# A change to a kernel

A Trainium2 kernel in raw Bass. Each change is traced through the code before it is run; then its result is given, and at the end why.

## The inputs

From the reference program:

~~~python
kernel_name = 'mk_gnn_preln_d4_gnn_r32_43f6e4'
~~~

The reference program's inputs, by name, type and shape:

~~~text
x: float32 [1250, 128]
src: int32 [21250]
dst: int32 [21250]
edge_attr_16: float32 [21250, 16]
edge_weight1: float32 [21250, 1]
L0_gnn_batch_num: int32 [8]
L0_gnn_W1: float32 [128, 128]
L0_gnn_W2: float32 [128, 128]
L0_gnn_Wo: float32 [128, 128]
L0_gnn_Wn: float32 [128, 128]
L0_gnn_gamma: float32 [128]
L0_gnn_beta: float32 [128]
L1_gnn_W_w: float32 [128, 128]
L1_gnn_W_b: float32 [128]
L1_gnn_a_w: float32 [4, 64]
L1_gnn_a_b: float32 [4]
L2_gnn_weights: float32 [5, 128, 256]
L2_gnn_atts: float32 [5, 2, 256]
L2_gnn_biases: float32 [5, 128]
L2_gnn_edge_ws: float32 [5, 256, 16]
L2_gnn_edge_bs: float32 [5, 256]
L3_gnn_W_in: float32 [128, 128]
L3_gnn_b_in: float32 [128]
L3_gnn_W1: float32 [128, 256]
L3_gnn_b1: float32 [256]
L3_gnn_W2: float32 [256, 128]
L3_gnn_b2: float32 [128]
L3_gnn_clearance: float32 [1]
~~~

## The kernel

This version passes the check below. Parts that the changes do not touch are left out, as marked.

~~~python
from contextlib import ExitStack
import concourse.bass as bass
from concourse import mybir
F32 = mybir.dt.float32
BF16 = mybir.dt.bfloat16
F16 = mybir.dt.float16
I32 = mybir.dt.int32
ALU = mybir.AluOpType
ACT = mybir.ActivationFunctionType
AX_X = mybir.AxisListType.X
P = 128
BIG = 1.0e30
NA = 17
# ... lines 14 to 19 stand in the diff
    def __init__(self, eng, done, start=0):
        self.eng, self.done, self.start, self.n = eng, done, start, 0
    def step(self, ins):
        self.n += 1
        ins.then_inc(self.done, 1)
        self.eng.wait_ge(self.done, self.start + self.n)
class Lot:
    def __init__(self, area):
        self.area, self.at = area, 0
    def take(self, shape, dt=F32):
        n = 1
        for k in shape[1:]:
            n *= k
        size = mybir.dt.size(dt) * n
        view = self.area[0:shape[0], self.at // 2:(self.at + size) // 2].bitcast(dt)
        self.at += -(-size // 32) * 32
        assert self.at <= 2 * self.area.shape[1]
        names = "abcd"[:len(shape) - 1]
        return view.rearrange(f"p ({' '.join(names)}) -> p {' '.join(names)}", **dict(zip(names, shape[1:])))
class Graph:
    pass
class Stage:
# ... lines 42 to 44 left out
    def sem(self, name):
        self.used += 1
        return self.held.enter_context(self.nc.semaphore(name, num=self.first + self.used - 1))
# ... lines 48 to 55 left out
def graph_kernel(nc, a, out):
    N, D = a["x"].shape
    E = a["src"].shape[0]
    T = -(-N // P)
    LAST = N - (T - 1) * P
    NP = T * P
    EA = E + N
    UP = 125
    UE, UN = E // UP, N // UP
    UC = UE + UN
    assert UP * UE == E and UP * UN == N and UC % 10 == 0
    USED = (EA + T * (P - 1)) // P
    CH = -(-USED // RING) * RING
    G = 2
    GC = 96
    NCH = G * GC
# ... lines 72 to 77 left out
    AT = H2 * NA
    ATT0 = 5 * 512
    table = nc.dram_tensor("node_rows", [NP, HF2], F32).ap()
    table1 = nc.dram_tensor("node_rows_narrow", [NP, D], F32).ap()
    sorted_d = nc.dram_tensor("sorted_edges", [NCH * P, REC], F32).ap()
    ctx = ExitStack()
    with ctx:
        def sb(name, shape, dt=F32):
            return ctx.enter_context(nc.sbuf_tensor(name, shape, dt))
        ps = ctx.enter_context(nc.psum_tensor("ps", [P, 4096], F32))
        lane = sb("lane", [P, P])
        lane16 = sb("lane16", [P, P], BF16)
        part = sb("part", [P, 1])
        ident = sb("ident", [P, P])
        ident16 = sb("ident16", [P, P], F16)
        identb = sb("identb", [P, P], BF16)
# ... lines 94 to 97 left out
        tens = sb("tens", [P, 10])
        nodeid = sb("nodeid", [P, NP], F16)
        chunkid = sb("chunkid", [P, NCH])
        x = sb("x_sb", [P, T, D])
        h = sb("h_sb", [P, T, D])
        hT = sb("hT", [P, NP])
        wide = sb("wide", [P, T, HF2])
# ... lines 105 to 112 stand in the diff
        ring = sb("ring", [P, RING, HF2])
        slot_idx = sb("slot_idx", [P, RING], I32)
        scratch = sb("scratch", [P, 3600])
        carry_in = sb("carry_in", [4, 2, NCH])
# ... lines 117 to 119 left out
        logits = sb("logits", [P, NCH, 4])
        attr_part = sb("attr_part", [P, NCH, L * H2])
        w0 = logits[:].rearrange("p c h -> p (c h)")[:, 0:4 * D].rearrange("p (n d) -> p n d", n=4)
# ... lines 123 to 130 left out
        cols = sb("cols", [P, 8])
        g = Graph()
        g.nc, g.a, g.out, g.N, g.D, g.T = nc, a, out, N, D, T
        g.LAST, g.NP, g.E, g.EA, g.UP, g.UE = LAST, NP, E, EA, UP, UE
        g.UN, g.UC, g.CH, g.G, g.GC, g.NCH = UN, UC, CH, G, GC, NCH
        g.H1, g.F1, g.H2, g.F2, g.L, g.HF2 = H1, F1, H2, F2, L, HF2
        g.HID, g.STEPS, g.DT, g.AT, g.ATT0, g.table = HID, STEPS, DT, AT, ATT0, table
# ... lines 138 to 145 stand in the diff
        g.chunk_rows = sorted_d.rearrange("(c p) k -> p c k", p=P)
        g.got = [ctx.enter_context(nc.semaphore(f"gathered{k}")) for k in range(RING)]
        g.put = [ctx.enter_context(nc.semaphore(f"scattered{k}")) for k in range(2)]
        g.gathered = 0
        g.stage = Stage(nc)
        g.sem = g.stage.sem
        g.scan_a, g.scan_b = h[:].rearrange("p t d -> p (t d)"), hT[:]
# ... lines 153 to 164 left out
def constants(g):
    nc = g.nc
    made, split, xin = g.sem("const_made"), g.sem("const_dve"), g.sem("x_loaded")
    T, LAST, NP = g.T, g.LAST, g.NP
    with nc.Block(name="constants") as block:
        @block.gpsimd
        def _(pool):
            pool.iota(g.lane[:], [[1, P]], base=1, channel_multiplier=0, allow_small_or_imprecise_dtypes=True)
            pool.iota(g.lane16[:], [[1, P]], base=1, channel_multiplier=0, allow_small_or_imprecise_dtypes=True)
            pool.iota(g.part[:], [[0, 1]], base=1, channel_multiplier=1, allow_small_or_imprecise_dtypes=True)
            pool.iota(g.tens[:], [[1, T]], base=0, channel_multiplier=0, allow_small_or_imprecise_dtypes=True)
            pool.iota(g.nodeid[:], [[1, NP]], base=0, channel_multiplier=0, allow_small_or_imprecise_dtypes=True)
# ... lines 177 to 179 left out
        def _(dve):
            dve.memset(g.x[:, T - 1, :], 0.0).then_inc(split, 1)
# ... lines 182 to 184 left out
            for out, op in ((g.ident, ALU.is_equal), (g.ident16, ALU.is_equal), (g.identb, ALU.is_equal),
                            (g.upper, ALU.is_gt), (g.lower, ALU.is_lt)):
                dve.tensor_scalar(out[:], g.lane[:], g.part[:, 0:1], None, op)
        @block.sync
        def _(sp):
            sp.dma_start(g.x[:, 0:T - 1, :], g.a["x"][0:(T - 1) * P, :].rearrange("(t p) d -> p t d", p=P)).then_inc(xin, 16)
            sp.wait_ge(split, 1)
            sp.dma_start(g.x[0:LAST, T - 1, :], g.a["x"][(T - 1) * P:, :]).then_inc(xin, 16)
            sp.wait_ge(xin, 32)
def sort_edges(g):
    nc, a = g.nc, g.a
    UP, UC, UE, UN, T, NCH = g.UP, g.UC, g.UE, g.UN, g.T, g.NCH
    B = 5
    PAIRS = UC // (2 * B)
    rec, scr = g.rec, g.scratch
    s_in, s_self, s_dve = g.sem("sort_in"), g.sem("sort_self"), g.sem("sort_dve")
    s_hot, s_tr, s_ev = g.sem("sort_onehot"), g.sem("sort_transposed"), g.sem("sort_evacuated")
    s_cnt, s_base, s_look, s_rank = g.sem("sort_counted"), g.sem("sort_base"), g.sem("sort_looked"), g.sem("sort_ranked")
    s_zero, s_pos = g.sem("sort_zeroed"), g.sem("sort_positions")
# ... lines 204 to 210 stand in the diff
        digits_i = sb("digits_i", [P, 4, UC], I32)
        attr_in = sb("attr_in", [P, UE, 16])
        w_in = sb("w_in", [P, UE])
        dst16 = sb("dst16", [P, UC], F16)
        dstf = sb("dstf", [P, UC])
        dhi = sb("dhi", [P, UC, T], BF16)
        hot = sb("hot", [P, 2, B, P], BF16)
        before = sb("before", [P, UC, 2, T], BF16)
        rank = sb("rank", [P, UC])
        eqs = sb("eqs", [P, 2, B, P], BF16)
        pos = sb("pos", [P, UC], I32)
        posf = sb("posf", [P, UC])
        stage = sb("stage", [P, 2, RING, REC])
        stage_i = sb("stage_i", [P, 2, RING], I32)
        nch = sb("nch", [P, 6, T])
        nch_i = sb("nch_i", [P, T], I32)
        tilef = sb("tilef", [P, NCH])
        past = sb("past", [P, NCH, T])
        packed = sb("packed", [P, NCH // RING])
# ... lines 230 to 236 stand in the diff
            def _(sp):
                sp.dma_start(ends_i[0:UP, 1, 0:UE], a["dst"].rearrange("(p c) -> p c", c=UE)).then_inc(s_in, 16)
                sp.dma_start(ends_i[0:UP, 0, 0:UE], a["src"].rearrange("(p c) -> p c", c=UE)).then_inc(s_in, 16)
                sp.dma_start(w_in[0:UP, :], a["edge_weight1"].rearrange("(p c) o -> p (c o)", c=UE)).then_inc(s_in, 16)
                sp.dma_start(attr_in[0:UP], a["edge_attr_16"].rearrange("(p c) k -> p c k", c=UE)).then_inc(s_in, 16)
                sp.wait_ge(s_zero, 1)
                sp.dma_start(g.sorted_d.rearrange("(p c) k -> p (c k)", p=P),
                             rec[:].rearrange("p c k -> p (c k)")).then_inc(s_zero, 16)
                sp.wait_ge(s_zero, 17)
            @block.gpsimd
            def _(pool):
                for side in range(2):
                    last = pool.iota(ends_i[0:UP, side, UE:UC], [[1, UN]], base=0, channel_multiplier=UN)
                last.then_inc(s_self, 1)
                with pool.Fori(0, UC // (2 * RING)) as i:
                    for u in range(2):
                        pool.wait_ge(s_zero, 17)
                        pool.wait_ge(s_stage, 2 * i + u + 1)
                        pool.sem_inc(s_round, 1)
# ... lines 256 to 258 left out
                for u in range(2):
                    pool.wait_ge(s_put[u], 16 * RING * (UC // (2 * RING)))
            @block.vector
            def _(dve):
                c = Chain(dve, s_dve)
                dve.memset(rec[:], 0.0).then_inc(s_zero, 1)
                dve.wait_ge(s_in, 64)
                dve.wait_ge(s_self, 1)
                for side in range(2):
                    dve.tensor_scalar(digits_i[0:UP, 2 * side, :], ends_i[0:UP, side, :], 7, None, ALU.arith_shift_right)
                    last = dve.tensor_scalar(digits_i[0:UP, 2 * side + 1, :], ends_i[0:UP, side, :], P - 1, None, ALU.bitwise_and)
# ... lines 270 to 282 left out
                with dve.Fori(0, PAIRS) as i:
                    for u in range(2):
                        dve.wait_ge(s_cnt, 2 * i + u + 1)
                        dve.tensor_tensor(hot[0:UP, u], g.lane16[0:UP, :].unsqueeze(1).broadcast_to([UP, B, P]),
                                          rec[0:UP, bass.ds((2 * i + u) * B, B), R_DLO].unsqueeze(2).broadcast_to([UP, B, P]),
                                          ALU.is_equal).then_inc(s_hot, 1)
                dve.wait_ge(s_ev, 2 + 2 * PAIRS)
                for t in range(T):
                    last = dve.tensor_tensor_scan(cum[:, :, t], g.ones[:, 0:1].broadcast_to([P, UC]), cnt[:, :, t],
                                                  0.0, ALU.mult, ALU.add)
                last.then_inc(s_base, 1)
# ... lines 294 to 304 left out
                dve.tensor_tensor(before[:, :, 1], cum, before[:, :, 0], ALU.subtract).then_inc(s_base, 1)
# ... lines 306 to 332 left out
            def _(pe):
                pe.sem_inc(s_cnt, 2)
                pe.wait_ge(s_dve, 1)
                with pe.Fori(0, PAIRS) as i:
                    for u in range(2):
                        pe.wait_ge(s_hot, 2 * i + u + 1)
                        pe.wait_ge(s_ev, 2 * i + u + 1)
                        turned = bank[2 + u].bitcast(BF16)
                        for k in range(B):
                            pe.transpose(turned[:, k * P:k * P + UP], hot[0:UP, u, k, :], g.identb[0:UP, 0:UP])
                        for k in range(B):
                            mm = pe.matmul(bank[4 + u][:, k * T:(k + 1) * T], hot[0:UP, u, k, :],
                                           dhi[0:UP, bass.ds((2 * i + u) * B + k, 1), :].rearrange("p o t -> p (o t)"), start=True, stop=True)
                        mm.then_inc(s_cnt, 1)
                pe.wait_ge(s_base, 1)
                pe.wait_ge(s_ev, 2 + 2 * PAIRS)
                pe.matmul(bank[0][:, 0:T], g.upper[:], cum[:, UC - 1, :], start=True, stop=True)
                pe.matmul(bank[1][:, 0:T], g.ones[:], cum[:, UC - 1, :], start=True, stop=True).then_inc(s_look, 1)
                pe.sem_inc(s_rank, 2)
                pe.wait_ge(s_dst16, 1)
                pe.wait_ge(s_base, 2)
                with pe.Fori(0, PAIRS) as i:
                    for u in range(2):
                        pe.wait_ge(s_rank, 2 * i + u + 1)
                        for k in range(B):
# ... lines 358 to 361 left out
                            mm = pe.matmul(bank[2 + 3 * u + k // 4][0:UP, (k % 4) * P:(k % 4) * P + UP],
                                           dst16[0:UP, bass.ds(col, 1)].broadcast_to([UP, UP]), g.ident16[0:UP, 0:UP],
                                           start=True, stop=True)
                        mm.then_inc(s_look, 1)
            @block.scalar
            def _(act):
                act.sem_inc(s_ev, 2)
                act.wait_ge(s_in, 64)
                act.wait_ge(s_self, 1)
                act.copy(dst16[0:UP, :], ends_i[0:UP, 1, :]).then_inc(s_dst16, 1)
                with act.Fori(0, PAIRS) as i:
                    for u in range(2):
                        act.wait_ge(s_cnt, 2 * i + u + 3)
                        turned = bank[2 + u].bitcast(BF16)[:, 0:B * P].rearrange("p (c e) -> p c e", e=P)
                        act.copy(hotT[:, bass.ds((2 * i + u) * B, B), 0:UP], turned[:, :, 0:UP])
                        act.copy(cnt[:, bass.ds((2 * i + u) * B, B), :],
                                 bank[4 + u][:, 0:B * T].rearrange("p (c t) -> p c t", t=T)).then_inc(s_ev, 1)
                act.wait_ge(s_pos, 1)
                for u in range(2):
                    act.copy(stage_i[0:UP, u, :], pos[0:UP, u * RING:(u + 1) * RING])
                    act.copy(stage[0:UP, u], rec[0:UP, u * RING:(u + 1) * RING, :]).then_inc(s_stage, 1)
                with act.Fori(1, UC // (2 * RING)) as i:
                    for u in range(2):
                        act.wait_ge(s_put[u], 16 * RING * i)
                        act.copy(stage_i[0:UP, u, :], pos[0:UP, bass.ds((2 * i + u) * RING, RING)])
                        act.copy(stage[0:UP, u], rec[0:UP, bass.ds((2 * i + u) * RING, RING), :]).then_inc(s_stage, 1)
            weights(g, block, s_pos)
def sorted_views(g):
# ... lines 390 to 402 stand in the diff
    inner = lot.take([P, G, 4])
    near = lot.take([P, 2, NCH])
    with nc.Block(name="views") as block:
        @block.sync
        def _(sp):
            sp.dma_start(rec[:], g.chunk_rows).then_inc(s_rec, 16)
            sp.wait_ge(s_rec, 16)
        @block.vector
        def _(dve):
            c = Chain(dve, s_dve)
            dve.tensor_scalar(ends[:, 0, :], g.part[:, 0:1].broadcast_to([P, 4]), 1.0, None, ALU.is_equal)
            dve.tensor_scalar(ends[:, 1, :], g.part[:, 0:1].broadcast_to([P, 4]), float(P), None, ALU.is_equal)
            dve.wait_ge(s_rec, 16)
            dve.tensor_copy(g.idx[:, 0, :], rec[:, :, R_SRC])
            dve.tensor_scalar(g.unreal[:], rec[:, :, R_REAL], -1.0, BIG, ALU.add, ALU.mult)
# ... lines 418 to 436 stand in the diff
            fwd, bwd = g.reset[:, 0, 0], g.reset[:, 1, 0]
            for way, own, nxt, edge in ((fwd, slice(1, P), slice(0, P - 1), 0), (bwd, slice(0, P - 1), slice(1, P), P - 1)):
                dve.tensor_tensor(way[:, :, own], dstrow[0:GC, :, own], dstrow[0:GC, :, nxt], ALU.not_equal)
                last = dve.memset(way[:, :, edge:edge + 1], 1.0)
            c.step(last)
            for way in (fwd, bwd):
                last = dve.tensor_scalar(way, way, -BIG, None, ALU.mult)
            c.step(last)
# ... lines 445 to 447 left out
            for k in range(4):
                last = dve.tensor_reduce(inner[0:GC, :, k], fwd[:, :, 1:P], AX_X, ALU.min)
            last.then_inc(s_inner, 1)
# ... lines 451 to 454 left out
            for at in (slice(1, NCH), slice(0, NCH - 1)):
                last = dve.tensor_tensor(g.carry_in[:, 0 if at.start else 1, at], near[0:4, 0, 1:NCH], near[0:4, 1, 0:NCH - 1],
                                         ALU.not_equal)
            c.step(last)
# ... lines 459 to 463 left out
        def _(pe):
            pe.sem_inc(s_tr, 2)
            pe.wait_ge(s_dst, 1)
            for n in range(G):
                pe.transpose(bank[6][0:GC, n * P:(n + 1) * P], dstf[:, n * GC:(n + 1) * GC], g.ident[:]).then_inc(s_rows, 1) \
                    if n == G - 1 else pe.transpose(bank[6][0:GC, n * P:(n + 1) * P], dstf[:, n * GC:(n + 1) * GC], g.ident[:])
            for side in range(2):
                mm = pe.matmul(bank[7][0:4, side * NCH:(side + 1) * NCH], ends[:, side, :], dstf, start=True, stop=True)
            mm.then_inc(s_near, 1)
            with pe.Fori(0, BATCHES) as i:
# ... lines 474 to 483 stand in the diff
                tr = pe.transpose(bank[5][0:4, n * GC:(n + 1) * GC], inner[0:GC, n, :], g.ident[0:GC, 0:GC])
            tr.then_inc(s_carry, 1)
        @block.scalar
        def _(act):
            act.sem_inc(s_ev, 2)
# ... lines 489 to 498 stand in the diff
    bank = [g.ps[:, 512 * k:512 * k + 512] for k in range(8)]
    lot = Lot(g.scratch[:].bitcast(BF16))
    att = lot.take([P, L * H2 * 2 * F2])
# ... lines 502 to 504 left out
    rows = lot.take([P, P])
    NR = 2 * L * H2 + 4
    count = lot.take([P, 1], I32)
    prod = g.wide[:].rearrange("p t f -> p (t f)")
    LOADS = 19
    @block.sync
    def _(sp):
# ... lines 512 to 520 left out
        load(g.cols[:, 5:6], a["L3_gnn_clearance"].partition_broadcast(P))
        sp.wait_ge(free, 1)
        load(ewn[:, :, :, 0:NA - 1], a["L2_gnn_edge_ws"].rearrange("l (h f) k -> f l h k", h=H2))
        load(rows[0:L * H2, :], a["L2_gnn_edge_bs"].rearrange("l (h f) -> (l h) f", h=H2))
        load(rows[L * H2:2 * L * H2, :], a["L2_gnn_atts"].rearrange("l h f -> (l h) f")[:, F2:])
# ... lines 526 to 533 left out
    def _(dve):
# ... lines 535 to 539 left out
        for src, folded, vec in ((g.w1x, g.w1x, a1), (g.bias1, g.bias1, a1)):
# ... lines 541 to 546 left out
        for l in range(L):
            for side in range(2):
                at = (l * 2 + side) % 4 * HF2
                part = prod[:, at:at + HF2].rearrange("p (h f) -> p h f", h=H2)
# ... lines 551 to 563 left out
    def _(pe):
        pe.wait_ge(s_in, 16 * LOADS)
        pe.transpose(bank[3][:, 0:NR], rows[0:NR, :], g.ident[0:NR, 0:NR]).then_inc(s_col, 1)
        pe.wait_ge(s_ewn, 1)
        for l in range(L):
            tr = pe.transpose(bank[l // 4][0:AT, (l % 4) * D:(l % 4) * D + D],
                              ewn[:, l].rearrange("p h k -> p (h k)"), g.ident[:])
        tr.then_inc(s_turn, 1)
        for l in range(L):
            for hd in range(H2):
                mm = pe.matmul(bank[2][0:NA, l * H2 + hd:l * H2 + hd + 1], ewn[:, l, hd, :], attj[:, l, hd:hd + 1],
                               start=True, stop=True)
        mm.then_inc(s_v, 1)
def attribute_logits(g):
    nc, L, H2, NCH = g.nc, g.L, g.H2, g.NCH
    q = {n: g.sem(f"attr_{n}") for n in ("weights", "staged", "turned", "copied", "products", "taken")}
    bank = [g.ps[:, 512 * k:512 * k + 512] for k in range(8)]
    B, ROWS = 4, 32
    PAIRS = NCH // (2 * B)
    lot = Lot(g.scratch[:].bitcast(BF16))
# ... lines 584 to 597 left out
            def take(n, u):
                dve.wait_ge(q["products"], n + 1)
                dve.tensor_copy(g.attr_part[:, bass.ds(n * B, B), :],
                                bank[6 + u][:, 0:B * L * H2].rearrange("p (c q) -> p c q", c=B)).then_inc(q["taken"], 1)
# ... lines 602 to 638 left out
    nc, T, D = g.nc, g.T, g.D
# ... lines 640 to 664 left out
def turn_nodes(g, pe, turned, banks=0):
    for t in range(g.T):
        tr = pe.transpose(g.ps[:, 512 * banks + t * P:512 * banks + (t + 1) * P], g.h[:, t, :], g.ident[:])
        if t % 4 == 3 or t == g.T - 1:
            tr.then_inc(turned, 1)
def turn_copies(g, act, turned, banks=0, start=0):
# ... lines 671 to 673 left out
        last = act.copy(g.hT[:, at:to], g.ps[:, 512 * banks + at:512 * banks + to])
# ... lines 675 to 677 left out
def pool_gathers(pool, g, rows, width, staged, free, round_, got, ready=None):
    H = RING // 2
# ... lines 680 to 687 left out
def block0(g):
    nc, T, D, N, NP, CH = g.nc, g.T, g.D, g.N, g.NP, g.CH
    bank = [g.ps[:, 512 * k:512 * k + 512] for k in range(8)]
    flat = g.wide[:].rearrange("p t f -> p (t f)")
    l1T, h2T = flat[:, 0:NP], flat[:, NP:2 * NP]
    H = RING // 2
# ... lines 694 to 730 left out
    got, before = g.got, g.gathered
    g.gathered += 16 * (CH // RING)
    s_hi, s_mid, s_rest, s_lo, s_sum = (g.sem(f"b0_{n}") for n in ("hi", "mid", "rest", "lo", "summed"))
    lot = Lot(g.scratch[:].bitcast(BF16))
    parts = lot.take([P, 3, 3, D], BF16)
    rest = lot.take([P, 3, D])
    hot = lot.take([P, 3, NP], BF16)
    with nc.Block(name="b0_edges") as block:
# ... lines 739 to 769 left out
        def _(pe):
# ... lines 771 to 773 left out
            with pe.Fori(0, CH // RING) as i:
                for k in range(RING):
                    c, m = i * RING + k, k % 3
                    pe.wait_ge(s_lo, c + 1)
                    pe.sem_inc(free, 1)
                    for part in range(3):
                        for n, (p, q) in enumerate(halves(g)):
                            mm = pe.matmul(bank[n][:, 0:q - p], parts[:, m, part, :], hot[:, m, p:q],
                                           start=False, stop=True, skip_group_check=True)
                    mm.then_inc(s_sum, 1)
    s_xn, s_out, s_dve, s_sq, s_std, s_norm, s_turn = (g.sem(f"b0_{n}") for n in
                                                       ("xn", "out", "dve", "var", "std", "normed", "turned"))
    s_sc2 = g.sem("b0_xn_scaled")
    lot = Lot(g.scratch[:].bitcast(BF16))
    xnT, oT, sq = lot.take([P, NP]), lot.take([P, NP]), l1T
    k = lot.take([P, 8])
    with nc.Block(name="b0_finish") as block:
# ... lines 791 to 797 left out
        def _(pe):
# ... lines 799 to 803 left out
            for t in range(T):
                w = P if t < T - 1 else g.LAST
                tr = pe.transpose(bank[t // 4][0:w, (t % 4) * D:(t % 4) * D + D], oT[:, t * P:t * P + w], g.ident[:])
                if t % 4 == 3 or t == T - 1:
                    tr.then_inc(s_turn, 1)
        @block.vector
        def _(dve):
# ... lines 811 to 817 left out
            for n, (p, q) in enumerate(halves(g)):
                dve.wait_ge(s_out, n + 1)
                last = dve.tensor_copy(oT[:, p:q], bank[3 + n][:, 0:q - p])
# ... lines 821 to 830 left out
            c.step(dve.tensor_tensor(k[:, 3:4], k[:, 3:4], g.cols[:, 0:1], ALU.mult))
            dve.tensor_scalar(oT[:, 0:N], oT[:, 0:N], k[:, 3:4], g.cols[:, 1:2], ALU.mult, ALU.add).then_inc(s_norm, 1)
            add_nodes(g, dve, bank, s_turn)
def add_nodes(g, dve, bank, turned):
    for t in range(0, g.T, 4):
        dve.wait_ge(turned, t // 4 + 1)
# ... lines 837 to 844 left out
def round_tiles(g, i):
    assert g.T <= 15 and 4 * RING <= 24
    _, packed = g.nc.values_load_multi_w_load_instructions(g.round_tiles[0:1, bass.ds(i, 1)], engines=[mybir.EngineType.PE],
                                                           min_val=ALL_ONE, max_val=g.T * ALL_ONE)
    return packed[0]
def tile_of(packed, k):
    return (packed >> (4 * k)) & 15 if k else packed & 15
# ... lines 852 to 875 stand in the diff
    ends = lot.take([P, 2, G, H])
    rowbuf = lot.take([4, 4, NCH])
    F0, M0 = g.scan_a[0:GC, 0:HG * P], g.scan_b[0:GC, 0:HG * P]
    lg = g.logits
    rows = bank[0:4]
# ... lines 881 to 890 stand in the diff
            with pe.Fori(0, GROUPS // 2) as i:
                for u in range(2):
# ... lines 893 to 903 stand in the diff
                tr = pe.transpose(bank[b // 4][0:GC, (b % 4) * P:(b % 4) * P + P], lg[:, (b % G) * GC:(b % G + 1) * GC, b // G], g.ident[:])
            tr.then_inc(q["edge_rows"], 1)
            for way, (scan, row_, carry, back) in enumerate(((q["scan0"], q["row0"], q["carry0"], q["carry0_turned"]),
                                                             (q["scan1"], q["row1"], q["carry1"], q["carry1_turned"]))):
                pe.wait_ge(scan, 1)
                for n in range(G):
                    tr = pe.transpose(bank[2 + way][0:H, n * GC:(n + 1) * GC], ends[0:GC, way, n, :], g.ident[0:GC, 0:GC])
                tr.then_inc(row_, 1)
                pe.wait_ge(carry, 1)
                for n in range(G):
                    tr = pe.transpose(bank[6 + way][0:GC, n * H:(n + 1) * H], rowbuf[0:H, 2 * way + 1, n * GC:(n + 1) * GC],
                                      g.ident[0:H, 0:H])
                tr.then_inc(back, 1)
            pe.wait_ge(q["maxima"], 1)
            for b in range(HG):
                tr = pe.transpose(bank[4 + b // 4][:, (b % 4) * GC:(b % 4 + 1) * GC], M0[:, b * P:(b + 1) * P], g.ident[0:GC, 0:GC])
            tr.then_inc(q["max_turned"], 1)
# ... lines 921 to 923 left out
            pe.sem_inc(q["summed"], 3)
            with pe.Fori(0, CH // RING) as i:
                packed = round_tiles(g, i) - ALL_ONE
                for k in range(RING):
# ... lines 928 to 931 left out
                    pe.sem_inc(q["free"], 1)
                    pe.matmul(g.ps[:, bass.ds(t * HF, HF)], hot[:, m, :], msg[:, m, 0:HF], start=False, stop=True,
                              skip_group_check=True)
                    pe.matmul(g.ps[:, bass.ds(t * EX + g.ATT0, EX)], hot[:, m, :], msg[:, m, HF:HF + EX], start=False, stop=True,
                              skip_group_check=True).then_inc(q["summed"], 1)
# ... lines 937 to 960 stand in the diff
                    dve.wait_ge(q["looked"], 2 * i + u + 1)
# ... lines 962 to 968 stand in the diff
                    dve.wait_ge(q["masked"], 2 * i + u + 3)
                    dve.tensor_reduce(lg[:, chunks, 0:H], masked[:, u, :].rearrange("p (c h w) -> p c h w", c=CB, h=H),
                                      AX_X, ALU.add).then_inc(q["reduced"], 1)
# ... lines 972 to 975 left out
            dve.tensor_tensor(ls, ls, g.unreal[:].unsqueeze(2).broadcast_to([P, NCH, H]), ALU.add).then_inc(q["logits"], 1)
            dve.wait_ge(q["edge_rows"], 1)
# ... lines 978 to 981 left out
            for way, (scan, row_, carry, back) in enumerate(((q["scan0"], q["row0"], q["carry0"], q["carry0_turned"]),
# ... lines 983 to 993 left out
                on = g.carry_on[0:H, way, :]
# ... lines 995 to 1005 left out
                last = sweep()
                if way == 0:
                    c.step(last)
            last.then_inc(q["maxima"], 1)
            dve.wait_ge(q["max_turned"], 1)
            for b in range(HG // 4):
                hs = lg[:, :, 2 * b:2 * b + 2].rearrange("p c h -> p h c")
                last = dve.tensor_tensor(hs, hs, bank[4 + b][:, 0:2 * NCH].rearrange("p (h c) -> p h c", h=2), ALU.subtract)
            last.then_inc(q["shifted"], 1)
            dve.wait_ge(q["weights"], 1)
            with dve.Fori(0, CH // RING) as i:
                for k in range(RING):
# ... lines 1018 to 1022 left out
                    if extra == "attributes":
# ... lines 1024 to 1027 left out
                        dve.tensor_scalar(msg[:, m, F:HF], g.ring[:, k, F:HF], lg[:, one, 1], None, ALU.mult).then_inc(q["dve_msg"], 1)
                    else:
                        dve.wait_ge(got[k], before + 16 * (i + 1))
                        dve.tensor_tensor(msg[:, m, 0:HF].rearrange("p (h f) -> p h f", h=H),
                                          g.ring[:, k, 0:HF].rearrange("p (h f) -> p h f", h=H),
                                          wt.unsqueeze(2).broadcast_to([P, H, F]), ALU.mult).then_inc(q["dve_msg"], 1)
        @block.scalar
        def _(act):
            for u in range(2):
                act.copy(g.slot_idx[:, u * half:(u + 1) * half], g.idx[:, 0, u * half:(u + 1) * half]).then_inc(q["staged"], 1)
# ... lines 1038 to 1063 left out
def block1(g):
    nc, T, D, H, F = g.nc, g.T, g.D, g.H1, g.F1
    attention(g, "b1", H, F, g.w1x[:], g.bias1, g.table1, g.ab1[:].unsqueeze(1).broadcast_to([P, g.NCH, H]), "weights")
    s_dve = g.sem("b1_finish")
# ... lines 1068 to 1078 left out
def block2(g):
    nc, T, D, L, H, F, AT = g.nc, g.T, g.D, g.L, g.H2, g.F2, g.AT
    HF = H * F
    bank = [g.ps[:, 512 * k:512 * k + 512] for k in range(8)]
    with nc.Fori(0, L) as l:
# ... lines 1084 to 1086 left out
        q = {n: g.sem(f"b2_finish_{n}") for n in names}
        lot = Lot(g.scratch[:].bitcast(BF16))
# ... lines 1089 to 1091 left out
        with nc.Block(name="b2_finish") as block:
            @block.vector
            def _(dve):
# ... lines 1095 to 1099 left out
                dve.tensor_tensor(att.rearrange("p t (h k) -> p t h k", h=H), sums,
                                  den.unsqueeze(3).broadcast_to([P, T, H, NA]), ALU.mult).then_inc(q["attr"], 1)
# ... lines 1102 to 1104 left out
                dve.sem_inc(q["read"], 1)
# ... lines 1106 to 1111 left out
            def _(pe):
                pe.wait_ge(q["attr"], 1)
                for t in range(T):
# ... lines 1115 to 1117 left out
                    tr = pe.transpose(bank[b][0:AT, (t % 4) * P:(t % 4) * P + P], att[:, t, :], g.ident[:])
                    if t % 4 == 3 or t == T - 1:
                        tr.then_inc(q["attr_turned"], 1)
                pe.wait_ge(q["attr_copied"], 3)
                pe.wait_ge(q["read"], 1)
                for t in range(T):
                    mm = pe.matmul(g.ps[:, t * D:(t + 1) * D], attT[:, t * P:(t + 1) * P],
                                   g.ew[:, bass.ds(l, 1), :].rearrange("p o d -> p (o d)"), start=True, stop=True)
                mm.then_inc(q["attr_sum"], 1)
                pe.wait_ge(q["h"], 1)
                turn_nodes(g, pe, q["turned"], banks=4)
            @block.scalar
            def _(act):
                for n in range(3):
                    act.wait_ge(q["attr_turned"], n + 1)
                    w = min(4, T - 4 * n) * P
                    act.copy(attT[:, n * 512:n * 512 + w], bank[6 + n % 2][0:AT, 0:w]).then_inc(q["attr_copied"], 1)
                turn_copies(g, act, q["turned"], banks=4)
        g.stage.clear()
    with nc.Block(name="b2_add") as block:
        @block.vector
        def _(dve):
            dve.tensor_tensor(g.x[:], g.x[:], g.h[:], ALU.add)
# ... lines 1141 to 1147 stand in the diff
    b_in, b2 = lot.take([P, D]), lot.take([P, D])
    keep = lot.take([P, 1])
    deg, rdeg = lot.take([P, T]), lot.take([P, T])
    aggT = lot.take([P, NP])
    tmp = lot.take([P, T, D])
    hot_d = lot.take([P, RING, P], BF16)
    lots = [Lot(g.scratch[:].bitcast(BF16)), Lot(g.wide[:].rearrange("p t f -> p (t f)").bitcast(BF16))]
    hot_s = [lots[k % 2].take([P, NP], BF16) for k in range(RING)]
    zT = g.wide[:].rearrange("p t f -> p (t f)").rearrange("p (k n) -> p k n", k=2)
    REGION = 4 * 512
    assert REGION == 1 << 11
    names = ("loaded", "hots", "summed", "taken", "dve", "degrees", "apart", "divided", "turned", "rows_back", "cols_back")
    q = {n: g.sem(f"b3_{n}") for n in names}
    assert T % 2 == 0
    with nc.Block(name="b3_counts") as block:
# ... lines 1163 to 1169 left out
        def _(dve):
            c = Chain(dve, q["dve"])
            c.step(dve.tensor_scalar(keep, g.cols[:, 5:6], 0.0, None, ALU.max))
            c.step(dve.tensor_scalar(keep, keep, -DT, 1.0, ALU.mult, ALU.add))
            with dve.Fori(0, CH // RING) as i:
                for k in range(RING):
# ... lines 1176 to 1180 left out
                    dve.tensor_scalar(hot_s[k], g.nodeid[:], g.rec[:, one, R_SRC], None, ALU.is_equal).then_inc(q["hots"], 1)
# ... lines 1182 to 1186 left out
            for t in range(T - 2, 0, -2):
                dve.tensor_tensor(C[:, t:t + 2, :], C[:, t:t + 2, :], C[:, t - 2:t, :], ALU.subtract).then_inc(q["apart"], 1)
                dve.wait_ge(q["apart"], (T - t) // 2)
            for t in range(T - 1):
                dve.wait_ge(q["turned"], 2 * t + 2)
                dve.tensor_copy(C[:, t, (t + 1) * P:NP], g.ps[:, REGION:REGION + (T - 1 - t) * P]).then_inc(q["cols_back"], 1)
        @block.tensor
        def _(pe):
            pe.sem_inc(q["summed"], RING)
            pe.sem_inc(q["taken"], 2)
            for b in range(8):
                pe.matmul(bank[b], g.zerob[:, 0:P], g.zerob[:], start=True, stop=True, skip_group_check=True)
            with pe.Fori(0, CH // RING) as i:
                packed = round_tiles(g, i)
                for k in range(RING):
# ... lines 1202 to 1205 left out
                    for p, e in halves(g):
                        mm = pe.matmul(g.ps[:, bass.ds(region + p, e - p)], hot_d[:, k, :], hot_s[k][:, p:e],
                                       start=False, stop=True, skip_group_check=True)
                    mm.then_inc(q["summed"], 1)
            pe.wait_ge(q["divided"], T)
            for t in range(T):
                if t:
                    pe.wait_ge(q["rows_back"], t)
                for s_ in range(t, T):
                    tr = pe.transpose(g.ps[:, (s_ - t) * P:(s_ - t + 1) * P], C[:, t, s_ * P:(s_ + 1) * P], g.ident[:])
                tr.then_inc(q["turned"], 1)
                if t < T - 1:
                    if t:
                        pe.wait_ge(q["cols_back"], t)
                    for s_ in range(t + 1, T):
                        tr = pe.transpose(g.ps[:, REGION + (s_ - t - 1) * P:REGION + (s_ - t) * P], C[:, s_, t * P:(t + 1) * P], g.ident[:])
                    tr.then_inc(q["turned"], 1)
# ... lines 1223 to 1243 left out
    with nc.Block(name="b3_steps") as block:
        @block.tensor
        def _(pe):
            for n, (p, e) in enumerate(parts):
                for t in range(p // P, e // P):
                    mm = pe.matmul(bank[5 + n][:, t * P - p:t * P - p + P], g.hT[:, t * P:(t + 1) * P], w_in, start=True, stop=True)
                mm.then_inc(q["start"], 1)
            def gather(i, n):
                p, e = parts[n]
                for s_ in range(T):
                    if n == 0 and s_ % 4 == 0:
                        pe.wait_ge(q["h"], 3 * i + s_ // 4 + 1)
                    mm = pe.matmul(bank[n][:, 0:e - p], g.h[:, s_, :], C[:, s_, p:e], start=s_ == 0, stop=s_ == T - 1)
# ... lines 1257 to 1288 left out
            def copy(i, n):
                p, e = parts[n]
                act.wait_ge(q["agg"], 3 * i + n + 1)
                act.copy(aggT[:, p:e], bank[n][:, 0:e - p]).then_inc(q["aggT"], 1)
# ... lines 1293 to 1361 left out
~~~

## The check

Each version is built for the chip and then run in the instruction-level simulator with its race detector on. The run must end, and the outputs must be finite and agree with the reference within bounds. A version can fail by a data race, a semaphore race, a deadlock, NaN or inf, wrong values, a read of memory that it has not written, or a refusal by the build. The simulator fills memory that was never written with NaN and refuses most reads of bytes that still belong to an earlier tile. The race detector takes semaphore waits and drains, with what follows from them, as order. Queue order serves between TensorE's matmuls and transposes, except in the row-tile case below; on another engine it does not order a compute instruction's write after an earlier compute instruction's read, whatever the distance. It also counts as data races, when nothing orders them, two engines on one PSUM bank and 32-partition quadrant, reads included; two matmuls from different row tiles of one tiling mode into one bank and quadrant; and two Pool instructions in which different Q7 cores both read or both write the same 16 partitions, the cores being counted from each operand's start partition. A wait on an engine's compute instruction covers its earlier compute instructions. Most reads of SBUF or PSUM bytes last written under another tensor's name are refused, padding included.

## Change 1, to the kernel above

~~~diff
--- before.py
+++ after.py
@@ -14,6 +14,7 @@
 REC = 24
 (R_SHI, R_SLO, R_DHI, R_DLO, R_W, R_ORIG, R_SRC, R_ATTR) = range(8)
 R_REAL = R_ATTR + NA - 1
+HALF = 64
 RING = 6
 ALL_ONE = (16 ** RING - 1) // 15
 class Chain:
@@ -105,8 +106,10 @@
         small = sb("small", [P, T, 8])
         stat = sb("stat", [P, 4, T])
         rec = sb("rec", [P, NCH, REC])
-        onehotT = sb("onehotT", [P, 2, NCH * P], BF16)
-        himask = sb("himask", [P, NCH, 2, T], BF16)
+        arena = sb("arena", [P, 2, NCH * P], BF16)
+        onehotT = arena[:, 0, :]
+        NB = NP // HALF
+        blockmask = arena[:, 1, 0:NCH * 2 * NB].rearrange("p (c s b) -> p c s b", s=2, b=NB)
         idx = sb("idx", [P, 2, NCH], I32)
         round_tiles = sb("round_tiles", [P, NCH // RING], I32)
         tile_end = sb("tile_end", [P, T], I32)
@@ -138,8 +141,8 @@
         g.table1, g.sorted_d, g.ps, g.lane, g.lane16, g.part = table1, sorted_d, ps, lane, lane16, part
         g.ident, g.ident16, g.identb, g.upper, g.lower, g.ones = ident, ident16, identb, upper, lower, ones
         g.zerob, g.tens, g.nodeid, g.chunkid, g.x, g.h = zerob, tens, nodeid, chunkid, x, h
-        g.hT, g.wide, g.small, g.stat, g.rec, g.onehotT = hT, wide, small, stat, rec, onehotT
-        g.himask, g.idx, g.round_tiles, g.tile_end, g.ring, g.slot_idx, g.scratch = himask, idx, round_tiles, tile_end, ring, slot_idx, scratch
+        g.hT, g.wide, g.small, g.stat, g.rec, g.arena, g.onehotT = hT, wide, small, stat, rec, arena, onehotT
+        g.blockmask, g.idx, g.round_tiles, g.tile_end, g.ring, g.slot_idx, g.scratch = blockmask, idx, round_tiles, tile_end, ring, slot_idx, scratch
         g.carry_in, g.carry_on, g.reset, g.unreal, g.logits, g.attr_part = carry_in, carry_on, reset, unreal, logits, attr_part
         g.w0, g.w1x, g.w2x, g.ew, g.attr_vec, g.bias1, g.ab1 = w0, w1x, w2x, ew, attr_vec, bias1, ab1
         g.bias2, g.floor2, g.cols = bias2, floor2, cols
@@ -204,7 +207,7 @@
     s_put = g.put
     s_stage, s_round, s_dst16 = g.sem("sort_staged"), g.sem("sort_put_round"), g.sem("sort_dst16")
     if True:
-        lot = Lot(g.onehotT[:, 1, :])
+        lot = Lot(g.arena[:, 1, :])
         def sb(name, shape, dt=F32):
             return lot.take(shape, dt)
         ends_i = sb("ends_i", [P, 2, UC], I32)
@@ -230,7 +233,7 @@
         cnt = scr[:, 0:UC * T].rearrange("p (c t) -> p c t", t=T)
         cum = scr[:, UC * T:2 * UC * T].rearrange("p (c t) -> p c t", t=T)
         picked = scr[:, 0:2 * UC * T].rearrange("p (c s t) -> p c s t", s=2, t=T)
-        hotT = g.onehotT[:, 0, 0:UC * P].rearrange("p (c e) -> p c e", e=P)
+        hotT = g.arena[:, 0, 0:UC * P].rearrange("p (c e) -> p c e", e=P)
         bank = [g.ps[:, 512 * k:512 * k + 512] for k in range(8)]
         with nc.Block(name="sort") as block:
             @block.sync
@@ -390,13 +393,17 @@
     nc = g.nc
     P_, T, NCH, GC, G = P, g.T, g.NCH, g.GC, g.G
     rec = g.rec
-    B = 3
+    B = 4
+    NB = g.NP // HALF
     BATCHES = NCH // (2 * B)
     s_rec, s_dve, s_hot, s_tr, s_ev = (g.sem(f"view_{n}") for n in ("records", "dve", "onehot", "turned", "copied"))
     s_dst, s_rows, s_near, s_inner, s_carry = (g.sem(f"view_{n}") for n in ("dst", "dst_rows", "first_last", "inner", "carry"))
+    s_digits = g.sem("view_row_numbers")
     bank = [g.ps[:, 512 * k:512 * k + 512] for k in range(8)]
     lot = Lot(g.scratch[:].bitcast(BF16))
-    hot = lot.take([P, 2, 2, B, P], BF16)
+    hot = lot.take([P, 2, B, 2, HALF], BF16)
+    digits_i = lot.take([P, 2, 2, NCH], I32)
+    digits = lot.take([P, 2, NCH, 2])
     dstf = lot.take([P, NCH])
     ends = lot.take([P, 2, 4])
     dstrow = lot.take([P, G, P])
@@ -418,19 +425,24 @@
             dve.scalar_tensor_tensor(dstf, rec[:, :, R_DHI], float(P), rec[:, :, R_DLO], ALU.mult, ALU.add).then_inc(s_dst, 1)
             dve.wait_ge(s_dst, 1)
             dve.tensor_scalar(g.idx[:, 1, :], dstf, -1.0, 0.0, ALU.add, ALU.max)
-            for side, field in ((0, R_DHI), (1, R_SHI)):
-                dve.tensor_tensor(g.himask[:, :, side, :], g.tens[:].unsqueeze(1).broadcast_to([P, NCH, T]),
-                                  rec[:, :, field].unsqueeze(2).broadcast_to([P, NCH, T]), ALU.is_equal)
+            dve.sem_inc(s_digits, 1)
+            dve.wait_ge(s_digits, 1)
+            for side in range(2):
+                dve.tensor_scalar(digits_i[:, 0, side, :], g.idx[:, 1 - side, :], HALF - 1, None, ALU.bitwise_and)
+                last = dve.tensor_scalar(digits_i[:, 1, side, :], g.idx[:, 1 - side, :], 6, None, ALU.arith_shift_right)
+            c.step(last)
+            for side in range(2):
+                dve.tensor_copy(digits[:, 0, :, side], digits_i[:, 0, side, :])
+                last = dve.tensor_copy(digits[:, 1, :, side], digits_i[:, 1, side, :])
+            c.step(last)
+            dve.tensor_tensor(g.blockmask[:], g.nodeid[:, 0:NB].unsqueeze(1).unsqueeze(1).broadcast_to([P, NCH, 2, NB]),
+                              digits[:, 1].unsqueeze(3).broadcast_to([P, NCH, 2, NB]), ALU.is_equal)
             with dve.Fori(0, BATCHES) as i:
                 for u in range(2):
                     dve.wait_ge(s_tr, 2 * i + u + 1)
-                    chunks = bass.ds((2 * i + u) * B, B)
-                    dve.tensor_tensor(hot[:, u, 0], g.lane16[:].unsqueeze(1).broadcast_to([P, B, P]),
-                                      rec[:, chunks, R_DLO].unsqueeze(2).broadcast_to([P, B, P]), ALU.is_equal)
-                    for k in range(B):
-                        last = dve.tensor_scalar(hot[:, u, 1, k, :], g.nodeid[:, 0:P], rec[:, bass.ds((2 * i + u) * B + k, 1), R_SLO],
-                                                 None, ALU.is_equal)
-                    last.then_inc(s_hot, 1)
+                    dve.tensor_tensor(hot[:, u], g.nodeid[:, 0:HALF].unsqueeze(1).unsqueeze(1).broadcast_to([P, B, 2, HALF]),
+                                      digits[:, 0, bass.ds((2 * i + u) * B, B), :].unsqueeze(3).broadcast_to([P, B, 2, HALF]),
+                                      ALU.is_equal).then_inc(s_hot, 1)
             dve.wait_ge(s_rows, 1)
             rows = bank[6][0:GC, 0:G * P].rearrange("p (g e) -> p g e", g=G)
             c.step(dve.tensor_copy(dstrow[0:GC], rows))
@@ -474,10 +486,9 @@
                 for u in range(2):
                     pe.wait_ge(s_hot, 2 * i + u + 1)
                     pe.wait_ge(s_ev, 2 * i + u + 1)
-                    for side in range(2):
-                        turned = bank[2 * u + side].bitcast(BF16)
-                        for k in range(B):
-                            tr = pe.transpose(turned[:, k * P:(k + 1) * P], hot[:, u, side, k, :], g.identb[:])
+                    turned = bank[u].bitcast(BF16)
+                    for k in range(B):
+                        tr = pe.transpose(turned[:, k * P:(k + 1) * P], hot[:, u, k].rearrange("p s e -> p (s e)"), g.identb[:])
                     tr.then_inc(s_tr, 1)
             pe.wait_ge(s_inner, 1)
             for n in range(G):
@@ -489,10 +500,7 @@
             with act.Fori(0, BATCHES) as i:
                 for u in range(2):
                     act.wait_ge(s_tr, 2 * i + u + 3)
-                    for side in range(2):
-                        last = act.copy(g.onehotT[:, side, bass.ds((2 * i + u) * B * P, B * P)],
-                                        bank[2 * u + side].bitcast(BF16)[:, 0:B * P])
-                    last.then_inc(s_ev, 1)
+                    act.copy(g.onehotT[:, bass.ds((2 * i + u) * B * P, B * P)], bank[u].bitcast(BF16)[:, 0:B * P]).then_inc(s_ev, 1)
 def weights(g, block, free):
     a, D, L, H1, F1, H2, F2, HF2, AT = g.a, g.D, g.L, g.H1, g.F1, g.H2, g.F2, g.HF2, g.AT
     s_in, s_dve, s_ewn, s_turn, s_v, s_col = (g.sem(f"wts_{n}") for n in ("loaded", "dve", "edge", "turned", "v", "columns"))
@@ -852,24 +860,25 @@
 def attention(g, name, H, F, weights_, bias, table, logit_terms, extra, layer=0, layers=1):
     nc, T, D, NCH, CH, G, GC = g.nc, g.T, g.D, g.NCH, g.CH, g.G, g.GC
     HF, S = H * F, 2 * H
-    CB = 24 // H
-    W20 = 2 * T
-    WIDTH = CB * H * W20
+    NB = g.NP // HALF
+    CB = 12 // H
+    WIDTH = CB * H * 2 * NB
     GROUPS = NCH // CB
     assert GROUPS % 2 == 0
     HG = H * G
     EX = g.AT if extra == "attributes" else H
     half = RING // 2
     bank = [g.ps[:, 512 * k:512 * k + 512] for k in range(8)]
-    names = ("rows", "rows_copied", "rows_read", "stored", "dve", "split", "looked", "masked", "logits", "edge_rows",
+    names = ("folded", "scores", "rows", "rows_copied", "stored", "dve", "split", "looked", "masked", "logits", "edge_rows",
              "scan0", "row0", "carry0", "carry0_turned", "scan1", "row1", "carry1", "carry1_turned", "maxima", "max_turned",
              "shifted", "weights", "staged", "free", "round", "act_msg", "dve_msg", "summed", "reduced")
     q = {n: g.sem(f"{name}_{n}") for n in names}
     got, before = g.got, g.gathered + 16 * (CH // RING) * layer
     g.gathered += 16 * (CH // RING) * layers
     lot = Lot(g.scratch[:].bitcast(BF16))
-    scores = lot.take([P, 2, 3, H, T], BF16)
-    rest = lot.take([P, 2, S, T])
+    scores = lot.take([P, 3, H, 2, NB], BF16)
+    folded = lot.take([P, S])
+    left = lot.take([P, 3, NB, S])
     msg = lot.take([P, 3, HF + EX])
     hot = lot.take([P, 3, P])
     masked = lot.take([P, 2, WIDTH])
@@ -881,10 +890,16 @@
     with nc.Block(name=name) as block:
         @block.tensor
         def _(pe):
+            pe.wait_ge(q["folded"], 1)
+            for b in range(NB):
+                for on in (0, HALF):
+                    mm = pe.matmul(bank[6][on:on + HALF, b * S:(b + 1) * S], g.hT[:, b * HALF:(b + 1) * HALF],
+                                   folded, start=True, stop=True)
+            mm.then_inc(q["scores"], 1)
             for t in range(T):
                 if t >= 4:
-                    pe.wait_ge(q["rows_read"], t - 3)
-                pe.matmul(rows[t % 4][:, 0:HF + S], g.hT[:, t * P:(t + 1) * P], weights_, start=True, stop=True).then_inc(q["rows"], 1)
+                    pe.wait_ge(q["rows_copied"], t - 3)
+                pe.matmul(rows[t % 4][:, 0:HF], g.hT[:, t * P:(t + 1) * P], weights_[:, 0:HF], start=True, stop=True).then_inc(q["rows"], 1)
             pe.sem_inc(q["masked"], 2)
             pe.sem_inc(q["reduced"], 2)
             pe.wait_ge(q["split"], 1)
@@ -893,11 +908,9 @@
                     pe.wait_ge(q["masked"], 2 * i + u + 1)
                     for k in range(CB):
                         c = (2 * i + u) * CB + k
-                        out = bank[4 + u][:, k * H * W20:(k + 1) * H * W20].rearrange("p (h s t) -> p h s t", h=H, s=2)
-                        for side in range(2):
-                            for part in range(3):
-                                mm = pe.matmul(out[:, :, side, :], g.onehotT[:, side, bass.ds(c * P, P)], scores[:, side, part],
-                                               start=part == 0, stop=part == 2)
+                        for part in range(3):
+                            mm = pe.matmul(bank[4 + u][:, k * H * 2 * NB:(k + 1) * H * 2 * NB], g.onehotT[:, bass.ds(c * P, P)],
+                                           scores[:, part].rearrange("p h s b -> p (h s b)"), start=part == 0, stop=part == 2)
                     mm.then_inc(q["looked"], 1)
             pe.wait_ge(q["logits"], 1)
             for b in range(HG):
@@ -937,24 +950,32 @@
         @block.vector
         def _(dve):
             c = Chain(dve, q["dve"])
-            small = g.small[:, :, 0:S]
+            dve.tensor_copy(folded, weights_[:, HF:HF + S]).then_inc(q["folded"], 1)
+            c.step(dve.memset(scores, 0.0))
+            dve.wait_ge(q["scores"], 1)
+            found = bank[6][:, 0:NB * S].rearrange("p (b s) -> p b s", b=NB)
+            if bias is not None:
+                last = dve.tensor_tensor(left[:, 0], found, bias[:, HF:HF + S].unsqueeze(1).broadcast_to([P, NB, S]), ALU.add)
+            else:
+                last = dve.tensor_copy(left[:, 0], found)
+            c.step(last)
+            ends_of = ((slice(0, HALF), 0, slice(0, H)), (slice(HALF, P), 1, slice(H, S)))
+            for n in range(3):
+                for on, side, cols in ends_of:
+                    last = dve.tensor_copy(scores[on, n, :, side, :].rearrange("p h b -> p b h"), left[on, n, :, cols])
+                if n < 2:
+                    c.step(last)
+                    for on, side, cols in ends_of:
+                        last = dve.tensor_tensor(left[on, n + 1, :, cols], left[on, n, :, cols],
+                                                 scores[on, n, :, side, :].rearrange("p h b -> p b h"), ALU.subtract)
+                    c.step(last)
+            last.then_inc(q["split"], 1)
             for t in range(T):
                 dve.wait_ge(q["rows"], t + 1)
                 if bias is not None:
                     dve.tensor_tensor(g.wide[:, t, 0:HF], rows[t % 4][:, 0:HF], bias[:, 0:HF], ALU.add).then_inc(q["rows_copied"], 1)
-                    last = dve.tensor_tensor(small[:, t, :], rows[t % 4][:, HF:HF + S], bias[:, HF:HF + S], ALU.add)
                 else:
                     dve.tensor_copy(g.wide[:, t, 0:HF], rows[t % 4][:, 0:HF]).then_inc(q["rows_copied"], 1)
-                    last = dve.tensor_copy(small[:, t, :], rows[t % 4][:, HF:HF + S])
-                last.then_inc(q["rows_read"], 1)
-            dve.wait_ge(q["rows_read"], T)
-            part = [scores[:, :, n] for n in range(3)]
-            src4 = small.rearrange("p t (s h) -> p s h t", s=2)
-            rest4 = [rest[:, n].rearrange("p (s h) t -> p s h t", s=2) for n in range(2)]
-            c.step(dve.tensor_copy(part[0], src4))
-            c.step(dve.tensor_tensor(rest4[0], src4, part[0], ALU.subtract))
-            c.step(dve.tensor_copy(part[1], rest4[0]))
-            dve.tensor_tensor(part[2], rest4[0], part[1], ALU.subtract).then_inc(q["split"], 1)
             with dve.Fori(0, GROUPS // 2) as i:
                 for u in range(2):
                     chunks = bass.ds((2 * i + u) * CB, CB)
@@ -962,7 +983,7 @@
                     dve.wait_ge(q["reduced"], 2 * i + u + 1)
                     dve.tensor_tensor(masked[:, u, :].rearrange("p (c h w) -> p c h w", c=CB, h=H),
                                       bank[4 + u][:, 0:WIDTH].rearrange("p (c h w) -> p c h w", c=CB, h=H),
-                                      g.himask[:, chunks].rearrange("p c s t -> p c (s t)").unsqueeze(2).broadcast_to([P, CB, H, W20]),
+                                      g.blockmask[:, chunks].rearrange("p c s b -> p c (s b)").unsqueeze(2).broadcast_to([P, CB, H, 2 * NB]),
                                       ALU.mult).then_inc(q["masked"], 1)
                 for u in range(2):
                     chunks = bass.ds((2 * i + u) * CB, CB)
@@ -1141,7 +1162,7 @@
 def block3(g):
     nc, a, T, D, NP, CH, HID, DT = g.nc, g.a, g.T, g.D, g.NP, g.CH, g.HID, g.DT
     bank = [g.ps[:, 512 * k:512 * k + 512] for k in range(8)]
-    flat = g.onehotT[:].rearrange("p s e -> p (s e)")
+    flat = g.arena[:].rearrange("p s e -> p (s e)")
     C = flat[:, 0:2 * T * NP].bitcast(F32).rearrange("p (t n) -> p t n", t=T)
     lot = Lot(flat[:, 2 * T * NP:])
     w_in, w1, w2 = lot.take([P, D]), lot.take([P, HID]), lot.take([P, 2, D])
~~~

### Trace

1. Hunks in order.
- `HALF = 64` is added.
- `onehotT` and `himask` become one tensor `arena` [P, 2, NCH*P] BF16. `onehotT` is its side 0 and `blockmask` [P, NCH, 2, NB] a view of side 1. `g` gets the new names.
- The sort takes its lot and `hotT` from `g.arena`.
- `sorted_views`: B goes 3 to 4; `hot`, `digits_i`, `digits` and semaphore `s_digits` are changed or new. The masks come from 6-bit digits of `g.idx`.
- PE turns into `bank[u]`; ACT does one copy per batch.
- `attention`: CB becomes `12 // H`; semaphores `folded` and `scores` are new, `rows_read` is gone; lots `scores`, `folded`, `left`.
- PE: score matmuls go into bank 6, row matmuls narrow to HF, and one lookup matmul serves both sides.
- DVE: a new split, and masking with `blockmask`.
- `block3` takes its area from `g.arena`.

2. Constants. `tens` has 10 columns for T, so T = 10, NP = 1280 and NB = 20. `zT` splits T*HF2 into 2*NP, so HF2 = 256. `ewn` puts f on all 128 partitions, so F2 = 128 and H2 = 2. `logits` has 4 heads, which fits H1 = 4 and F1 = 32. NCH = 192.

3. Arena. Side 1 holds 24576 elements and `blockmask` needs 192*2*20 = 7680. Its bytes are last written under the name `arena`, by the sort or by the view block, so the name matches. Per partition, `arena` is as large as the old `onehotT` and the separate `himask` disappears; SBUF use falls.

4. Lot of `sorted_views`: 2048 + 3072 + 3072 + 768 + 32 + 1024 + 32 + 1536 = 11584 bytes against 3600*4 = 14400. It fits.

5. Row numbers on the vector queue. In order:
`dve.tensor_copy(g.idx[:, 0, :], rec[:, :, R_SRC])`;
the `scalar_tensor_tensor` into `dstf` with `.then_inc(s_dst, 1)`;
`dve.wait_ge(s_dst, 1)`;
`dve.tensor_scalar(g.idx[:, 1, :], dstf, -1.0, 0.0, ALU.add, ALU.max)`, which carries no increment;
`dve.sem_inc(s_digits, 1)`;
`dve.wait_ge(s_digits, 1)`;
then, for side 0, `dve.tensor_scalar(digits_i[:, 0, side, :], g.idx[:, 1 - side, :], ...)`, which reads `g.idx[:, 1, :]`.
Does the wait on `s_digits` cover the write of `g.idx[:, 1, :]`? The increment is not attached to that `tensor_scalar`; it is a free-standing semaphore operation. The Trainium skill's PSUM page classes semaphore operations as sequencer-only: the sequencer waits only until earlier instructions are dispatched, and an increment standing behind an engine instruction is no completion signal. So `s_digits` can reach 1 while the write is in flight, and the wait passes at once.

6. Does anything else order that pair? The `s_dst` wait precedes the write, so it covers `idx[:, 0]` and `dstf` but not `idx[:, 1]`. No engine instruction stands between write and read; the wait and increment are handled by the sequencer. The Trainium skill's VectorE page says the flush after each operation does not make a same-engine read-after-write safe, and that a semaphore is needed. The first read of `g.idx[:, 1, :]`, the side-0 bitwise_and, is therefore unordered after its write. The shift that reads it again is likewise uncovered until `c.step(last)`. The side-1 reads of `g.idx[:, 0, :]` are covered through `s_dst`. This is a same-memory pair without order, present on every schedule.

7. Other `sem_inc` uses in print: `pe.sem_inc(free, 1)` directly follows `pe.wait_ge(s_lo, c + 1)`, and others prime counts at a block's start. There the increment follows a wait or no work. The lines before `dve.sem_inc(q["read"], 1)` are left out.

8. Rest of the view block. Both later digit steps end in `c.step(last)`, so `digits_i` and `digits` are settled before use. Side 0 is destination (`idx[:, 1]`), side 1 source. Padding rows clamp to destination 0 and are still pushed down by `unreal`.
BATCHES = 192/8 = 24. `s_tr` starts at 2: the DVE waits 1, 2, then for i = 12 25, 26, and for i = 23 47, 48. ACT waits 3, 4 up to 49, 50, and PE raises it to 50. PE writes 4*128 bf16 = 1024 bytes in bank 0 or 1, guarded by `s_ev`, also primed by 2. Batches u = 0 and 1 use separate banks. The ACT copy covers 512 columns, 48 times, filling 24576. This closes.

9. Score matmuls. `pe.wait_ge(q["folded"], 1)` follows the DVE copy into `folded`. Outputs are `bank[6][on:on + HALF, b*S:(b+1)*S]` at partitions 0 and 64: two column tiles with full K, hence one row tile, which the PSUM page permits in one bank. With `start=True` each time, cleared bits do not hurt because nothing accumulates. S = 8 gives 160 columns, S = 4 gives 80. The last matmul increments `scores`, and PE completes in program order, so the DVE reads bank 6 after all 40. Later work on bank 6 comes behind `carry0`. Closed.

10. The split. `scores` is zeroed and stepped, so rows 0-63 stay zero in side-1 columns and rows 64-127 in side-0 columns. `left[:, 0]` is stepped; for n = 0 and 1 each copy and subtraction is stepped; for n = 2 the last copy increments `split`, covering its earlier neighbour. Both tensor inputs of each subtraction start at the same partition, 0 or 64, so the quadrant hang rule is not met. `dve.memset(scores, 0.0)` has four free dims but is contiguous; whether the builder folds them is not printed.

11. Lookup. The one-hot column of an edge holds one 1 in rows 0-63 and one in rows 64-127, so the product gives destination scores in s = 0 and source scores in s = 1 per block. For H = 4, CB = 3, 160 columns per chunk, 480 per bank and 64 groups; for H = 2, CB = 6, 80 columns, 480 and 32 groups. Parts 0 to 2 accumulate consecutively, so one group is open at a time. `blockmask` picks one block per side and the reduce adds both.

12. Rows. PE waits `rows_copied` t-3 before reusing bank t % 4; the DVE increments it on its only read of that bank. The removed `rows_read` wait has no remaining printed user.

13. Attention lot, H = 4: 960 + 32 + 1920 + 1600 + 1536 + 3840 + 64 + 3072 = 13024. H = 2: 480 + 32 + 960 + 3488 + 1536 + 3840 + 32 + 3072 = 13440. Both are under 14400.

14. Weighing. Layout, banks, counts and space close. The one certain fault is the detached increment of step 5: `g.idx[:, 1, :]` is read by the next vector instruction with no completion wait. A build refusal over the five-dim memset would come earlier but is only possible. The forecast is a data race in the views block. It would pass only if the simulator let a bare increment stand for completion.

Verdict before the run: it fails with a data race (chance of passing: 12 in 100).

### Result

The version failed with a data race.

~~~text
RaceCondition: Single-core race (core 0)
READ(idx) without proper synchronization with prior op WRITE(idx) which is DVE instruction #353, but this READ is only synchronized with DVE instructions through #352.
Prior Instruction I-1132 : DVE TensorScalarPtr wait:S[view_dst]>=1 out=[dt.int32@idx_set+192:[[384, 128], [1, 192]]] in=[dt.float32@scratch_set+2048:[[3600, 128], [1, 192]], -1, 0] op0=AluOpType.add reverse0=False op1=AluOpType.max reverse1=False apply_transpose=False is_tensor_scalar_addr=False is_scalar_tensor_tensor=False is_tensor_tensor_scan=False negate_second_output=False 
Current Instruction I-1135 : DVE TensorScalarPtr wait:S[view_row_numbers]>=1 out=[dt.int32@scratch_set+512:[[3600, 128], [1, 192]]] in=[dt.int32@idx_set+192:[[384, 128], [1, 192]], 63] op0=AluOpType.bitwise_and reverse0=False op1=AluOpType.bypass reverse1=False apply_transpose=False is_tensor_scalar_addr=False is_scalar_tensor_tensor=False is_tensor_tensor_scan=False negate_second_output=False 
~~~

## Trying a fix

Steps 5 and 6 found it: I-1132 is the clamp writing `g.idx[:, 1, :]` (#353), and I-1135 is the side-0 `bitwise_and`, ordered only through #352 despite `view_row_numbers>=1`. The increment must ride on the clamp. Printed free-standing increments elsewhere only prime counts or follow waits, except `q["read"]`, whose predecessors are left out.

~~~diff
--- before.py
+++ after.py
@@ -425,6 +425,5 @@
             dve.scalar_tensor_tensor(dstf, rec[:, :, R_DHI], float(P), rec[:, :, R_DLO], ALU.mult, ALU.add).then_inc(s_dst, 1)
             dve.wait_ge(s_dst, 1)
-            dve.tensor_scalar(g.idx[:, 1, :], dstf, -1.0, 0.0, ALU.add, ALU.max)
-            dve.sem_inc(s_digits, 1)
+            dve.tensor_scalar(g.idx[:, 1, :], dstf, -1.0, 0.0, ALU.add, ALU.max).then_inc(s_digits, 1)
             dve.wait_ge(s_digits, 1)
             for side in range(2):
~~~

`s_digits` now reaches 1 only when the clamp has completed, so the existing wait orders both side-0 digit reads after it. The count stays 1, and no space or semaphore is added. The run got past the build, which removes the doubt over the memset of `scores`. Everything after the first digit read is still unproven: the two-column-tile score matmuls, the split and the lookup could hide a second fault, but their waits and space closed in the trace. Chance of passing: 84 in 100.

The patched version passed the check.

The run confirms that an increment carried by the clamp orders both side 0 digit reads, and no second fault showed; the patched version was not run on a chip. The patch cures the fault and gives up nothing, since the wait already stood there. One claim is too narrow: "except `q["read"]`". `pe.sem_inc(q["free"], 1)` also stands behind left-out lines, 928 to 931. No printed line calls for another mend.

## Why change 1 failed

The deciding rule comes from the Trainium skill's PSUM page: an increment signals completion when it sits on the producing engine instruction, not on a sequencer operation behind it. Before the change no printed line of the view block read the clamped rows back, since the masks came from `rec`, so the unmarked write needed no wait there.

On a chip the order is not guaranteed. Stale reads were measured there for a per-partition scalar and for the tail of a just-written tile. Whether this same-length read starting at the same element goes stale is not run.

The trace in hindsight. Steps 5 and 6 decided it. Step 7 is false in "prime counts at a block's start" and in "There the increment follows a wait or no work": `pe.sem_inc(q["masked"], 2)` follows the ten row matmuls, and `pe.sem_inc(s_rank, 2)` follows two matmuls; both only prime counts, so they signal no completion. Step 2's "splits T*HF2 into 2*NP, so HF2 = 256" is a guess: the rearrange fixes only k=2. `ATT0 = 5 * 512` with T = 10 supports the 256. The recounted sums 11584, 13024 and 13440 bytes hold. Step 14's doubt about the memset is settled for this build: the failing version reached the race check, and the patched version keeps that line and passed.

To carry over. When a compute engine's write gains a dependent read that must wait for it, check that the awaited increment is attached to that write, to a later instruction of that engine's datapath or to a drain behind it, or follows a wait or drain that covers it; a bare `sem_inc` queued behind it with neither between shows only that it was dispatched.
